# A change to a kernel

A Trainium2 kernel in raw Bass. Each change is traced through the code before it is run; then its result is given, and at the end why.

## The kernel

This version passes the check below.

~~~python
import concourse.bass as bass
from concourse import mybir
from contextlib import ExitStack
P = 128
QUAD = 32
def dlrm_tower_kernel(nc, dense, ids, tables, W1, b1, W2, b2, W3, y):
    fp32, fp32r, fp16, i32 = mybir.dt.float32, mybir.dt.float32r, mybir.dt.float16, mybir.dt.int32
    ALU = mybir.AluOpType
    ACT = mybir.ActivationFunctionType
    B, D = dense.shape
    F = len(tables)
    N = F + 1
    H1, H2 = W2.shape
    TILES = B // P
    PAIRS = TILES // 2
    PAIR_ROWS = N * (N - 1) // 2
    LANES = P // QUAD
    MQ = -(-(N - 1) // LANES)
    UNITS = 4
    UG = P // LANES // UNITS
    BANK = 512
    HC1, HC2 = H1 // P, H2 // P
    LOOKUP = (13, 16, 19, 4, 11)
    GROUPS = ((0, 1, 2, 3), (5, 6, 7, 8), (20, 21, 22, 23), (9, 10, 14, 17), (12, 15, 18), (24, 25, 26))
    NG, GROUP, NL = len(GROUPS), len(GROUPS[0]), len(LOOKUP)
    assert sorted(LOOKUP + sum(GROUPS, ())) == list(range(N)) and GROUPS[0][0] == 0
    ROWS = tables[LOOKUP[0] - 1].shape[0]
    assert all(tables[n - 1].shape[0] == ROWS for n in LOOKUP)
    LC = -(-ROWS // P)
    LP = ROWS // LC
    assert LP * LC == ROWS
    JOBS = [(0, 1), (2,), (3,), (4,)]
    JOB_OF = {x: g for g, job in enumerate(JOBS) for x in job}
    SLOT = {x: job.index(x) for job in JOBS for x in job}
    assert sorted(JOB_OF) == list(range(NL))
    NJ = len(JOBS)
    SHARE = 8
    OHB = 4
    def runs(features):
        out, a = [], 0
        while a < len(features):
            e = a + 1
            step = features[e] - features[a] if e < len(features) else 1
            while e < len(features) and step > 0 and features[e] - features[e - 1] == step:
                e += 1
            out.append((a, features[a], features[e - 1] + 1, step if e > a + 1 else 1, e - a))
            a = e
        return out
    def columns(q):
        return min(MQ, N - 1 - MQ * q)
    def rows_of_chunk(mm):
        return QUAD * sum(mm < columns(q) for q in range(LANES))
    def pair_row(n, m):
        return D + n * (2 * N - n - 1) // 2 + (m - n - 1)
    pair_runs = []
    for n in range(N - 1):
        for q in range(LANES):
            lo = max(0, n - MQ * q)
            if lo < columns(q):
                pair_runs.append((n, lo, columns(q), q))
    def uses_of(jobs):
        first = [("T", 0, k) for k in range(NG)]
        second = [("T", 1, k) for k in range(NG)]
        if not jobs:
            return first + second
        return first + [("J", 0)] + second + [("J", g) for g in range(1, NJ)]
    PRO = [("J", g) for g in range(NJ)]
    STEADY = len(uses_of(True))
    assert len(PRO) % 2 == 0 and STEADY % 2 == 0
    ctx = ExitStack()
    with ctx:
        def sb(name, shape, dt=fp32):
            return ctx.enter_context(nc.sbuf_tensor(name, shape, dt))
        def pb(name, shape):
            return ctx.enter_context(nc.psum_tensor(name, shape, fp32))
        def sem(name):
            return ctx.enter_context(nc.semaphore(name))
        ident = sb("ident", [P, P])
        ident16 = sb("ident16", [P, P], fp16)
        w_dense = sb("w_dense", [D, H1])
        w_dense2 = sb("w_dense2", [D, H1])
        w_pair = sb("w_pair", [P, MQ, H1])
        w2_sb = sb("w2_sb", [P, HC1, H2])
        w3_sb = sb("w3_sb", [P, HC2])
        b1_sb = sb("b1_sb", [P, HC1])
        b2_sb = sb("b2_sb", [P, HC2])
        stage = sb("stage", [LP, 3, LC * D])
        tab_h = sb("tab_h", [LP, NL, LC, D])
        tab_l = sb("tab_l", [LP, NL, LC, D])
        row_i = sb("row_i", [LP, LC], i32)
        row = sb("row", [LP, LC])
        ids_all = sb("ids_all", [P, TILES, F], i32)
        ids16 = sb("ids16", [P, NL, TILES], fp16)
        onehot = sb("onehot", [LP, OHB, LC, 2 * P])
        stash = sb("stash", [D, NL, 2 * P])
        idx = sb("idx", [P, 2, F], i32)
        emb = sb("emb", [P, 2, NG, GROUP, D])
        featT = sb("featT", [D, 2, P, QUAD])
        denseT = sb("denseT", [D, 2, P])
        pairs = sb("pairs", [P, MQ, P])
        h1 = sb("h1", [P, HC1, P])
        h2 = sb("h2", [P, HC2, P])
        y_sb = sb("y_sb", [P, TILES])
        ps_t = pb("ps_t", [P, 2, BANK])
        ps_g = pb("ps_g", [P, 2, UG, P])
        ps_m = pb("ps_m", [P, BANK])
        ps_id = pb("ps_id", [P, 2, 2 * P])
        s_wd, s_wp, s_w2, s_ids = sem("s_wd"), sem("s_wp"), sem("s_w2"), sem("s_ids")
        s_stage = [sem(f"s_stage{x}") for x in range(3)]
        s_gather = [[sem(f"s_gather{b}_{k}") for k in range(NG)] for b in range(2)]
        s_idx = [sem(f"s_idx{b}") for b in range(2)]
        s_dense = [sem(f"s_dense{b}") for b in range(2)]
        s_open = sem("s_open")
        s_out = sem("s_out")
        s_zero, s_zero_feat, s_ident0, s_ident, s_ident16, s_row0, s_row, s_ids16, s_wsum = (
            sem(n) for n in ("s_zero", "s_zero_feat", "s_ident0", "s_ident", "s_ident16", "s_row0", "s_row",
                             "s_ids16", "s_wsum"))
        s_tab_h, s_tab_l = sem("s_tab_h"), sem("s_tab_l")
        s_tr, s_gram, s_p1, s_p2, s_py = (sem(n) for n in ("s_tr", "s_gram", "s_p1", "s_p2", "s_py"))
        s_id, s_looked = sem("s_id"), sem("s_looked")
        s_use_v, s_use_a, s_dt = sem("s_use_v"), sem("s_use_a"), sem("s_dt")
        s_onehot, s_placed = sem("s_onehot"), sem("s_placed")
        s_gram_v, s_gram_a = sem("s_gram_v"), sem("s_gram_a")
        s_h1, s_h2, s_y = sem("s_h1"), sem("s_h2"), sem("s_y")
        block = ctx.enter_context(nc.Block())
        dense_t = dense.rearrange("(p t) d -> t p d", t=TILES)
        ids_t = ids.rearrange("(p t) f -> t p f", t=TILES)
        def unit_move(u, j, q):
            c = columns(q)
            m0 = (N - 1) * j + MQ * q
            s0 = u * UG * LANES + j
            return (pairs[QUAD * q:QUAD * (q + 1), 0:c, s0:s0 + LANES * (UG - 1) + 1:LANES]
                    .rearrange("p m g -> p g m"),
                    ps_g[QUAD * j:QUAD * (j + 1), u % 2, :, m0:m0 + c])
        def group_moves(bank, b, k):
            return [(featT[:, b, :, f0:end:step].rearrange("p s f -> p f s"),
                     ps_t[:, bank, a * P:(a + n) * P].rearrange("p (f s) -> p f s", s=P))
                    for a, f0, end, step, n in runs(GROUPS[k])]
        def stash_moves(b):
            return [(featT[:, b, :, f0:end:step].rearrange("p s f -> p f s"),
                     stash[:, a:a + n, b * P:(b + 1) * P])
                    for a, f0, end, step, n in runs(LOOKUP)]
        def job_move(bank, g):
            n = len(JOBS[g])
            return (stash[:, JOBS[g][0]:JOBS[g][0] + n, :].rearrange("p x s -> p (x s)"),
                    ps_t[:, bank, 0:n * 2 * P])
        def all_pairs(eng, pair):
            pair(0, True, True)
            with eng.Fori(1, PAIRS - 1) as i:
                pair(i, False, True)
            pair(PAIRS - 1, False, False)
        def place(use, i, jobs):
            p = uses_of(jobs).index(use)
            return p % 2, len(PRO) // 2 + STEADY // 2 * i + p // 2
        def transposed(i, b, k):
            return (2 * i + b) * NG + k + 1
        def looked_up(g, r):
            return NL * r + JOBS[g][-1] + 1
        @block.sync
        def _(sp):
            def load_tile(i, b):
                sp.dma_start(idx[:, b, :], ids_t[2 * i + b]).then_inc(s_idx[b], 16)
                sp.dma_start(emb[:, b, 0, 0, :], dense_t[2 * i + b]).then_inc(s_dense[b], 16)
            def load_table(x):
                if x >= 3:
                    sp.wait_ge(s_tab_h, x - 2)
                    sp.wait_ge(s_tab_l, x - 2)
                sp.dma_start(stage[:, x % 3, :],
                             tables[LOOKUP[x] - 1].rearrange("(p c) d -> p (c d)", c=LC)).then_inc(s_stage[x % 3], 16)
            load_tile(0, 0)
            sp.dma_start(ids_all[:], ids.rearrange("(p t) f -> p t f", t=TILES)).then_inc(s_ids, 16)
            load_table(0)
            load_table(1)
            load_tile(0, 1)
            load_table(2)
            sp.dma_start(w_dense[:], W1[0:D, :]).then_inc(s_wd, 16)
            sp.dma_start(w_dense2[:], W1[D + PAIR_ROWS:D + PAIR_ROWS + D, :]).then_inc(s_wd, 16)
            sp.wait_ge(s_zero, 1)
            for z, (n, lo, hi, q) in enumerate(pair_runs):
                if z % SHARE == 0 and 3 + z // SHARE < NL:
                    load_table(3 + z // SHARE)
                r = pair_row(n, 1 + MQ * q + lo)
                part = QUAD * q + n
                sp.dma_start(w_pair[part:part + 1, lo:hi, :],
                             W1[r:r + hi - lo, :].rearrange("(a r) h -> a r h", a=1)).then_inc(s_wp, 16)
            sp.dma_start(w2_sb[:], W2.rearrange("(c p) n -> p c n", p=P)).then_inc(s_w2, 16)
            with nc.allow_non_contiguous_dma(reason="bias and last-layer vectors, 4 bytes a partition"):
                sp.dma_start(b1_sb[:], b1.rearrange("(c p) -> p c", p=P)).then_inc(s_w2, 16)
                sp.dma_start(b2_sb[:], b2.rearrange("(c p) -> p c", p=P)).then_inc(s_w2, 16)
                sp.dma_start(w3_sb[:], W3.rearrange("(c p) o -> p (c o)", p=P)).then_inc(s_w2, 16)
            def pair(i, jobs):
                for b in range(2):
                    sp.wait_ge(s_tr, transposed(i - 1, b, NG - 1))
                    load_tile(i, b)
            with sp.Fori(1, PAIRS) as i:
                pair(i, True)
            sp.wait_ge(s_y, TILES)
            sp.dma_start(y.rearrange("(p t) o -> p (t o)", t=TILES), y_sb[:]).then_inc(s_out, 16)
            sp.wait_ge(s_out, 16)
        @block.gpsimd
        def _(pool):
            pool.memset(ident[:], 0.0).then_inc(s_ident0, 1)
            pool.wait_ge(s_ident0, 1)
            pool.affine_select(out=ident[:], in_=ident[:], compare_op=ALU.not_equal, fill=1.0, base=0,
                               pattern=[[-1, P]], channel_multiplier=1).then_inc(s_ident, 1)
            pool.iota(row_i[:], pattern=[[1, LC]], base=0, channel_multiplier=LC).then_inc(s_row0, 1)
            pool.memset(w_pair[:], 0.0).then_inc(s_zero, 1)
            def tile(i, b):
                pool.wait_ge(s_idx[b], 16 * (i + 1))
                pool.sem_inc(s_open, 1)
                for k in range(NG):
                    for x, n in enumerate(GROUPS[k]):
                        if n:
                            pool.indirect_dma_start(
                                emb[:, b, k, x, :], None, tables[n - 1][:, :],
                                bass.IndirectOffsetOnAxis(ap=idx[:, b, n - 1:n], axis=0),
                            ).then_inc(s_gather[b][k], 16)
            for b in range(2):
                tile(0, b)
            with pool.Fori(1, PAIRS) as i:
                for b in range(2):
                    tile(i, b)
        @block.vector
        def _(dve):
            nc.vector.memset(featT[:, :, :, N:QUAD], 0.0).then_inc(s_zero_feat, 1)
            dve.wait_ge(s_row0, 1)
            nc.vector.tensor_copy(row[:], row_i[:]).then_inc(s_row, 1)
            dve.wait_ge(s_ident, 1)
            nc.vector.tensor_copy(ident16[:], ident[:]).then_inc(s_ident16, 1)
            dve.wait_ge(s_ids, 16)
            for x, n in enumerate(LOOKUP):
                nc.vector.tensor_copy(ids16[:, x, :], ids_all[:, :, n - 1]).then_inc(s_ids16, 1)
            dve.wait_ge(s_row, 1)
            def one_hots(x, r):
                dve.wait_ge(s_id, NJ * r + JOB_OF[x] + 1)
                before = NL * r + x - OHB + 1 if x >= OHB else NL * (r - 1) + (x + OHB if x + OHB < NL else x) + 1
                if x >= OHB or not (isinstance(r, int) and r == 0):
                    dve.wait_ge(s_looked, before)
                for c in range(LC):
                    last = nc.vector.tensor_scalar(onehot[:, x % OHB, c, :].bitcast(fp32r), ps_id[0:LP, SLOT[x], :],
                                                   row[:, c:c + 1], None, ALU.is_equal)
                last.then_inc(s_onehot, 1)
            def evacuate(use, i, jobs):
                bank, _ = place(use, i, jobs)
                if bank:
                    return
                if use[0] == "J":
                    dve.wait_ge(s_looked, looked_up(use[1], i + 1))
                    dve.wait_ge(s_placed, 2 * (i + 1))
                    nc.vector.tensor_copy(*job_move(0, use[1])).then_inc(s_use_v, 1)
                    return
                _, b, k = use
                dve.wait_ge(s_tr, transposed(i, b, k))
                if k == 0:
                    nc.vector.tensor_copy(denseT[:, b, :], ps_t[:, 0, 0:P]).then_inc(s_dt, 1)
                for move in group_moves(0, b, k):
                    last = nc.vector.tensor_copy(*move)
                last.then_inc(s_use_v, 1)
            def gram(i, b, units):
                t = 2 * i + b
                for u in units:
                    dve.wait_ge(s_gram, t * UNITS + u + 1)
                    for j in (0, 1):
                        for q in range(LANES):
                            last = nc.vector.tensor_copy(*unit_move(u, j, q))
                    last.then_inc(s_gram_v, 1)
            for g in range(NJ):
                for x in JOBS[g]:
                    one_hots(x, 0)
                for x in JOBS[g]:
                    dve.wait_ge(s_stage[x % 3], 16 * (x // 3 + 1))
                    dve.wait_ge(s_tab_h, x + 1)
                    nc.vector.tensor_tensor(tab_l[:, x].rearrange("p c d -> p (c d)").bitcast(fp32r), stage[:, x % 3, :],
                                            tab_h[:, x].rearrange("p c d -> p (c d)"), ALU.subtract).then_inc(s_tab_l, 1)
                if g % 2:
                    dve.wait_ge(s_looked, looked_up(g - 1, 0))
                    nc.vector.tensor_copy(*job_move(0, g - 1)).then_inc(s_use_v, 1)
            dve.wait_ge(s_wd, 32)
            nc.vector.tensor_tensor(w_dense[:], w_dense[:], w_dense2[:], ALU.add).then_inc(s_wsum, 1)
            def evacuate_tile(i, b, jobs, g):
                for k in range(NG):
                    evacuate(("T", b, k), i, jobs)
                    if jobs and k % 2 == 0 and k // 2 < len(JOBS[g]):
                        one_hots(JOBS[g][k // 2], i + 1)
            def pair(i, first, jobs):
                evacuate_tile(i, 0, jobs, 0)
                if jobs:
                    one_hots(JOBS[1][0], i + 1)
                    evacuate(("J", 0), i, jobs)
                    for x in JOBS[1][1:]:
                        one_hots(x, i + 1)
                gram(i, 0, range(UNITS))
                evacuate_tile(i, 1, jobs, 2)
                if jobs:
                    evacuate(("J", 1), i, jobs)
                    for x in JOBS[3]:
                        one_hots(x, i + 1)
                gram(i, 1, (0, 1))
                if jobs:
                    evacuate(("J", 2), i, jobs)
                gram(i, 1, (2, 3))
                if jobs:
                    evacuate(("J", 3), i, jobs)
            all_pairs(dve, pair)
        @block.scalar
        def _(act):
            for x in range(NL):
                act.wait_ge(s_stage[x % 3], 16 * (x // 3 + 1))
                nc.scalar.copy(tab_h[:, x].rearrange("p c d -> p (c d)").bitcast(fp32r),
                               stage[:, x % 3, :]).then_inc(s_tab_h, 1)
                if x == JOBS[2][-1]:
                    act.wait_ge(s_looked, looked_up(1, 0))
                    nc.scalar.copy(*job_move(1, 1)).then_inc(s_use_a, 1)
            act.wait_ge(s_looked, looked_up(3, 0))
            nc.scalar.copy(*job_move(1, 3)).then_inc(s_use_a, 1)
            def evacuate(use, i, jobs):
                bank, _ = place(use, i, jobs)
                if not bank:
                    return
                if use[0] == "J":
                    act.wait_ge(s_looked, looked_up(use[1], i + 1))
                    act.wait_ge(s_placed, 2 * (i + 1))
                    nc.scalar.copy(*job_move(1, use[1])).then_inc(s_use_a, 1)
                    return
                _, b, k = use
                act.wait_ge(s_tr, transposed(i, b, k))
                if k == 0:
                    nc.scalar.copy(denseT[:, b, :], ps_t[:, 1, 0:P]).then_inc(s_dt, 1)
                for move in group_moves(1, b, k):
                    last = nc.scalar.copy(*move)
                last.then_inc(s_use_a, 1)
            def gram(i, b, units):
                t = 2 * i + b
                for u in units:
                    act.wait_ge(s_gram, t * UNITS + u + 1)
                    for j in (2, 3):
                        for q in range(LANES):
                            last = nc.scalar.copy(*unit_move(u, j, q))
                    last.then_inc(s_gram_a, 1)
            def relu1(t):
                act.wait_ge(s_p1, t + 1)
                for c in range(HC1):
                    last = nc.scalar.activation(h1[:, c, :], ps_m[:, c * P:(c + 1) * P], ACT.Relu,
                                                bias=b1_sb[:, c:c + 1])
                last.then_inc(s_h1, 1)
            def relu2(t):
                act.wait_ge(s_p2, t + 1)
                for c in range(HC2):
                    last = nc.scalar.activation(h2[:, c, :], ps_m[:, c * P:(c + 1) * P], ACT.Relu,
                                                bias=b2_sb[:, c:c + 1])
                last.then_inc(s_h2, 1)
            def take_y(t):
                act.wait_ge(s_py, t + 1)
                nc.scalar.copy(y_sb[:, bass.ds(t, 1)], ps_m[:, HC2 * P:HC2 * P + 1]).then_inc(s_y, 1)
            def pair(i, first, jobs):
                act.wait_ge(s_use_v, len(PRO) // 2 + STEADY // 2 * i)
                act.wait_ge(s_use_a, len(PRO) // 2 + STEADY // 2 * i)
                if not first:
                    act.wait_ge(s_gram, 2 * i * UNITS)
                evacuate(("T", 0, 0), i, jobs)
                evacuate(("T", 0, 1), i, jobs)
                for b in range(2):
                    for move in stash_moves(b):
                        last = nc.scalar.copy(*move)
                    last.then_inc(s_placed, 1)
                for k in range(2, NG):
                    evacuate(("T", 0, k), i, jobs)
                if not first:
                    relu1(2 * i - 1)
                    relu2(2 * i - 1)
                if jobs:
                    evacuate(("J", 0), i, jobs)
                if not first:
                    take_y(2 * i - 1)
                gram(i, 0, range(UNITS))
                for k in range(NG):
                    evacuate(("T", 1, k), i, jobs)
                if first:
                    act.wait_ge(s_w2, 64)
                relu1(2 * i)
                relu2(2 * i)
                if jobs:
                    evacuate(("J", 1), i, jobs)
                take_y(2 * i)
                gram(i, 1, (0, 1))
                if jobs:
                    evacuate(("J", 2), i, jobs)
                gram(i, 1, (2, 3))
                if jobs:
                    evacuate(("J", 3), i, jobs)
            all_pairs(act, pair)
            relu1(TILES - 1)
            relu2(TILES - 1)
            take_y(TILES - 1)
        @block.tensor
        def _(pe):
            pe.wait_ge(s_ident16, 1)
            pe.wait_ge(s_ids16, NL)
            def spread_ids(g, r):
                if g >= 1 or not (isinstance(r, int) and r == 0):
                    pe.wait_ge(s_onehot, NL * r + JOBS[g][0])
                for x in JOBS[g]:
                    for b in range(2):
                        last = nc.tensor.matmul(ps_id[:, SLOT[x], b * P:(b + 1) * P],
                                                ids16[:, x, bass.ds(2 * r + b, 1)].to_broadcast([P, P]),
                                                ident16[:], start=True, stop=True)
                last.then_inc(s_id, 1)
            def lookup(g, r, bank, freed, some=(0, 1)):
                if some[0] == 0 and not (isinstance(freed, int) and freed == 0):
                    pe.wait_ge(s_use_a if bank else s_use_v, freed)
                for x in JOBS[g][some[0]:some[-1] + 1]:
                    if isinstance(r, int) and r == 0:
                        pe.wait_ge(s_tab_h, x + 1)
                        pe.wait_ge(s_tab_l, x + 1)
                    pe.wait_ge(s_onehot, NL * r + x + 1)
                    out = ps_t[:, bank, SLOT[x] * 2 * P:(SLOT[x] + 1) * 2 * P]
                    for c in range(LC):
                        for part in (tab_h, tab_l):
                            last = nc.tensor.matmul(out, part[:, x, c, :].bitcast(fp32r),
                                                    onehot[:, x % OHB, c, :].bitcast(fp32r),
                                                    start=(c == 0 and part is tab_h),
                                                    stop=(c == LC - 1 and part is tab_l))
                    last.then_inc(s_looked, 1)
            def job(g, i, some=(0, 1)):
                bank, freed = place(("J", g), i, True)
                lookup(g, i + 1, bank, freed, some)
            def transposes(i, b, jobs, groups):
                for k in groups:
                    bank, freed = place(("T", b, k), i, jobs)
                    pe.wait_ge(s_use_a if bank else s_use_v, freed)
                    if k == 0:
                        pe.wait_ge(s_dense[b], 16 * (i + 1))
                    pe.wait_ge(s_gather[b][k], 16 * (len(GROUPS[k]) - (k == 0)) * (i + 1))
                    for x in range(len(GROUPS[k])):
                        last = nc.tensor.transpose(ps_t[:, bank, x * P:(x + 1) * P], emb[:, b, k, x, :], ident[:])
                    last.then_inc(s_tr, 1)
            def gram(i, b, units, jobs):
                t = 2 * i + b
                if units[0] == 0:
                    for k in (NG - 2, NG - 1):
                        bank, freed = place(("T", b, k), i, jobs)
                        pe.wait_ge(s_use_a if bank else s_use_v, freed + 1)
                    pe.wait_ge(s_placed, t + 1)
                    if isinstance(t, int) and t == 0:
                        pe.wait_ge(s_zero_feat, 1)
                for u in units:
                    if not isinstance(t, int) or t * UNITS + u >= 2:
                        pe.wait_ge(s_gram_v, t * UNITS + u - 1)
                        pe.wait_ge(s_gram_a, t * UNITS + u - 1)
                    for g in range(UG):
                        s0 = (u * UG + g) * LANES
                        last = nc.tensor.matmul(ps_g[:, u % 2, g, 0:LANES * (N - 1)],
                                                featT[:, b, s0:s0 + LANES, :],
                                                featT[:, b, s0:s0 + LANES, 1:N], start=True, stop=True)
                    last.then_inc(s_gram, 1)
            def layer1_ready(t):
                if isinstance(t, int) and t == 0:
                    pe.wait_ge(s_wsum, 1)
                    pe.wait_ge(s_wp, 16 * len(pair_runs))
                    pe.wait_ge(s_w2, 64)
                else:
                    pe.wait_ge(s_y, t)
                pe.wait_ge(s_dt, t + 1)
                pe.wait_ge(s_gram_v, (t + 1) * UNITS)
                pe.wait_ge(s_gram_a, (t + 1) * UNITS)
            def layer1(b, c):
                cols = slice(c * P, (c + 1) * P)
                nc.tensor.matmul(ps_m[:, cols], w_dense[:, cols], denseT[:, b, :], start=True, stop=False)
                for mm in range(MQ):
                    rows = rows_of_chunk(mm)
                    last = nc.tensor.matmul(ps_m[:, cols], w_pair[0:rows, mm, cols], pairs[0:rows, mm, :],
                                            start=False, stop=(mm == MQ - 1))
                if c == HC1 - 1:
                    last.then_inc(s_p1, 1)
            def layer1_and_transposes(t, i, b, jobs):
                transposes(i, b, jobs, (0, 1))
                layer1_ready(t)
                for c in range(HC1):
                    layer1(1 - b, c)
                    if c + 2 < NG:
                        transposes(i, b, jobs, (c + 2,))
            def layer2(t):
                pe.wait_ge(s_h1, t + 1)
                for c2 in range(HC2):
                    for c in range(HC1):
                        last = nc.tensor.matmul(ps_m[:, c2 * P:(c2 + 1) * P], w2_sb[:, c, c2 * P:(c2 + 1) * P],
                                                h1[:, c, :], start=(c == 0), stop=(c == HC1 - 1))
                last.then_inc(s_p2, 1)
            def layer3(t):
                pe.wait_ge(s_h2, t + 1)
                for c2 in range(HC2):
                    last = nc.tensor.matmul(ps_m[:, HC2 * P:HC2 * P + 1], h2[:, c2, :], w3_sb[:, c2:c2 + 1],
                                            start=(c2 == 0), stop=(c2 == HC2 - 1))
                last.then_inc(s_py, 1)
            spread_ids(0, 0)
            for g in range(NJ):
                if g + 1 < NJ:
                    spread_ids(g + 1, 0)
                lookup(g, 0, g % 2, g // 2)
            def pair(i, first, jobs):
                if jobs:
                    spread_ids(0, i + 1)
                if first:
                    transposes(i, 0, jobs, range(NG))
                else:
                    layer1_and_transposes(2 * i - 1, i, 0, jobs)
                if jobs:
                    job(0, i, (0,))
                    spread_ids(1, i + 1)
                if not first:
                    layer2(2 * i - 1)
                if jobs:
                    job(0, i, (1,))
                if not first:
                    layer3(2 * i - 1)
                gram(i, 0, range(UNITS), jobs)
                if jobs:
                    spread_ids(2, i + 1)
                layer1_and_transposes(2 * i, i, 1, jobs)
                if jobs:
                    job(1, i, (0,))
                    spread_ids(3, i + 1)
                layer2(2 * i)
                if jobs:
                    job(1, i, (1,))
                layer3(2 * i)
                gram(i, 1, (0, 1), jobs)
                if jobs:
                    job(2, i)
                gram(i, 1, (2, 3), jobs)
                if jobs:
                    job(3, i)
            all_pairs(pe, pair)
            layer1_ready(TILES - 1)
            for c in range(HC1):
                layer1(1, c)
            layer2(TILES - 1)
            layer3(TILES - 1)
_F = 26
_INS = (['r_dense_features', 'ids'] + [f'tbl_{f}' for f in range(_F)]
        + ['W_top1', 'b_top1', 'W_top2', 'b_top2', 'W_top3'])
def kernel(**inputs):
    import numpy as _np
    import concourse.bacc as _bacc
    from concourse import mybir as _mybir
    from concourse.bass_utils import run_bass_kernel_spmd as _run
    nc = _bacc.Bacc("TRN2", target_bir_lowering=False, num_devices=1)
    arrays, args = {}, []
    for name in _INS:
        a = _np.ascontiguousarray(inputs[name])
        arrays[f"in_{name}_dram"] = a
        args.append(nc.dram_tensor(f"in_{name}_dram", a.shape, _mybir.dt.from_np(a.dtype), kind="ExternalInput").ap())
    batch = inputs['r_dense_features'].shape[0]
    out = nc.dram_tensor("out_0_dram", (batch, 1), _mybir.dt.float32, kind="ExternalOutput").ap()
    dlrm_tower_kernel(nc, args[0], args[1], args[2:2 + _F], *args[2 + _F:], out)
    r = _run(nc, [arrays], core_ids=[0])
    return r.results[0]["out_0_dram"]
~~~

## The check

Each version is built for the chip and then run in the instruction-level simulator with its race detector on. The run must end, and the outputs must be finite and agree with the reference within bounds. A version can fail by a data race, a semaphore race, a deadlock, NaN or inf, wrong values, a read of memory that it has not written, or a refusal by the build. The simulator fills memory that was never written with NaN and refuses most reads of bytes that still belong to an earlier tile.

## Change 1, to the kernel above

~~~diff
--- before.py
+++ after.py
@@ -16,6 +16,7 @@
     PAIR_ROWS = N * (N - 1) // 2
     LANES = P // QUAD
     MQ = -(-(N - 1) // LANES)
+    Z = MQ + 1
     UNITS = 4
     UG = P // LANES // UNITS
     BANK = 512
@@ -48,8 +49,6 @@
         return out
     def columns(q):
         return min(MQ, N - 1 - MQ * q)
-    def rows_of_chunk(mm):
-        return QUAD * sum(mm < columns(q) for q in range(LANES))
     def pair_row(n, m):
         return D + n * (2 * N - n - 1) // 2 + (m - n - 1)
     pair_runs = []
@@ -79,12 +78,14 @@
         ident16 = sb("ident16", [P, P], fp16)
         w_dense = sb("w_dense", [D, H1])
         w_dense2 = sb("w_dense2", [D, H1])
-        w_pair = sb("w_pair", [P, MQ, H1])
+        w1_h = sb("w1_h", [P, Z, H1])
+        w1_l = sb("w1_l", [P, Z, H1])
         w2_sb = sb("w2_sb", [P, HC1, H2])
         w3_sb = sb("w3_sb", [P, HC2])
         b1_sb = sb("b1_sb", [P, HC1])
         b2_sb = sb("b2_sb", [P, HC2])
-        stage = sb("stage", [LP, 3, LC * D])
+        early = sb("early", [P, 3 * LC * D])
+        stage = early[0:LP, :].rearrange("p (x c) -> p x c", x=3)
         tab_h = sb("tab_h", [LP, NL, LC, D])
         tab_l = sb("tab_l", [LP, NL, LC, D])
         row_i = sb("row_i", [LP, LC], i32)
@@ -96,10 +97,12 @@
         idx = sb("idx", [P, 2, F], i32)
         emb = sb("emb", [P, 2, NG, GROUP, D])
         featT = sb("featT", [D, 2, P, QUAD])
-        denseT = sb("denseT", [D, 2, P])
-        pairs = sb("pairs", [P, MQ, P])
-        h1 = sb("h1", [P, HC1, P])
-        h2 = sb("h2", [P, HC2, P])
+        z_raw = early[:, 0:Z * 2 * P].rearrange("p (z s) -> p z s", z=Z)
+        z_h = sb("z_h", [P, Z, 2 * P])
+        z_l = sb("z_l", [P, Z, 2 * P])
+        h1 = early[:, Z * 2 * P:(Z + HC1) * 2 * P].rearrange("p (c s) -> p c s", c=HC1)
+        h2 = sb("h2", [P, HC2, 2 * P])
+        w_pair = featT[:, 1].rearrange("p s f -> p (s f)")[:, 0:MQ * H1].rearrange("p (m h) -> p m h", m=MQ)
         y_sb = sb("y_sb", [P, TILES])
         ps_t = pb("ps_t", [P, 2, BANK])
         ps_g = pb("ps_g", [P, 2, UG, P])
@@ -115,21 +118,23 @@
         s_zero, s_zero_feat, s_ident0, s_ident, s_ident16, s_row0, s_row, s_ids16, s_wsum = (
             sem(n) for n in ("s_zero", "s_zero_feat", "s_ident0", "s_ident", "s_ident16", "s_row0", "s_row",
                              "s_ids16", "s_wsum"))
+        s_w1_h, s_w1_l, s_zero_z = sem("s_w1_h"), sem("s_w1_l"), sem("s_zero_z")
         s_tab_h, s_tab_l = sem("s_tab_h"), sem("s_tab_l")
         s_tr, s_gram, s_p1, s_p2, s_py = (sem(n) for n in ("s_tr", "s_gram", "s_p1", "s_p2", "s_py"))
         s_id, s_looked = sem("s_id"), sem("s_looked")
         s_use_v, s_use_a, s_dt = sem("s_use_v"), sem("s_use_a"), sem("s_dt")
         s_onehot, s_placed = sem("s_onehot"), sem("s_placed")
         s_gram_v, s_gram_a = sem("s_gram_v"), sem("s_gram_a")
+        s_z_h, s_z_l = sem("s_z_h"), sem("s_z_l")
         s_h1, s_h2, s_y = sem("s_h1"), sem("s_h2"), sem("s_y")
         block = ctx.enter_context(nc.Block())
         dense_t = dense.rearrange("(p t) d -> t p d", t=TILES)
         ids_t = ids.rearrange("(p t) f -> t p f", t=TILES)
-        def unit_move(u, j, q):
+        def unit_move(b, u, j, q):
             c = columns(q)
             m0 = (N - 1) * j + MQ * q
-            s0 = u * UG * LANES + j
-            return (pairs[QUAD * q:QUAD * (q + 1), 0:c, s0:s0 + LANES * (UG - 1) + 1:LANES]
+            s0 = b * P + u * UG * LANES + j
+            return (z_raw[QUAD * q:QUAD * (q + 1), 0:c, s0:s0 + LANES * (UG - 1) + 1:LANES]
                     .rearrange("p m g -> p g m"),
                     ps_g[QUAD * j:QUAD * (j + 1), u % 2, :, m0:m0 + c])
         def group_moves(bank, b, k):
@@ -156,6 +161,13 @@
             return (2 * i + b) * NG + k + 1
         def looked_up(g, r):
             return NL * r + JOBS[g][-1] + 1
+        def z_raw_free(eng, i, b):
+            if isinstance(i, int) and i == 0:
+                eng.wait_ge(s_tab_h, NL)
+                eng.wait_ge(s_tab_l, NL)
+            else:
+                eng.wait_ge(s_z_h, 2 * i + b - 1)
+                eng.wait_ge(s_z_l, 2 * i + b - 1)
         @block.sync
         def _(sp):
             def load_tile(i, b):
@@ -194,7 +206,7 @@
                     load_tile(i, b)
             with sp.Fori(1, PAIRS) as i:
                 pair(i, True)
-            sp.wait_ge(s_y, TILES)
+            sp.wait_ge(s_y, PAIRS)
             sp.dma_start(y.rearrange("(p t) o -> p (t o)", t=TILES), y_sb[:]).then_inc(s_out, 16)
             sp.wait_ge(s_out, 16)
         @block.gpsimd
@@ -222,7 +234,7 @@
                     tile(i, b)
         @block.vector
         def _(dve):
-            nc.vector.memset(featT[:, :, :, N:QUAD], 0.0).then_inc(s_zero_feat, 1)
+            nc.vector.memset(featT[:, 0, :, N:QUAD], 0.0).then_inc(s_zero_feat, 1)
             dve.wait_ge(s_row0, 1)
             nc.vector.tensor_copy(row[:], row_i[:]).then_inc(s_row, 1)
             dve.wait_ge(s_ident, 1)
@@ -252,18 +264,26 @@
                 _, b, k = use
                 dve.wait_ge(s_tr, transposed(i, b, k))
                 if k == 0:
-                    nc.vector.tensor_copy(denseT[:, b, :], ps_t[:, 0, 0:P]).then_inc(s_dt, 1)
+                    z_raw_free(dve, i, b)
+                    nc.vector.tensor_copy(z_raw[:, MQ, b * P:(b + 1) * P], ps_t[:, 0, 0:P]).then_inc(s_dt, 1)
                 for move in group_moves(0, b, k):
                     last = nc.vector.tensor_copy(*move)
                 last.then_inc(s_use_v, 1)
             def gram(i, b, units):
                 t = 2 * i + b
+                if units[0] == 0:
+                    z_raw_free(dve, i, b)
                 for u in units:
                     dve.wait_ge(s_gram, t * UNITS + u + 1)
                     for j in (0, 1):
                         for q in range(LANES):
-                            last = nc.vector.tensor_copy(*unit_move(u, j, q))
+                            last = nc.vector.tensor_copy(*unit_move(b, u, j, q))
                     last.then_inc(s_gram_v, 1)
+            def split(i, b):
+                cols = slice(b * P, (b + 1) * P)
+                dve.wait_ge(s_z_h, 2 * i + b + 1)
+                nc.vector.tensor_tensor(z_l[:, :, cols].bitcast(fp32r), z_raw[:, :, cols], z_h[:, :, cols],
+                                        ALU.subtract).then_inc(s_z_l, 1)
             for g in range(NJ):
                 for x in JOBS[g]:
                     one_hots(x, 0)
@@ -275,6 +295,11 @@
                 if g % 2:
                     dve.wait_ge(s_looked, looked_up(g - 1, 0))
                     nc.vector.tensor_copy(*job_move(0, g - 1)).then_inc(s_use_v, 1)
+            dve.wait_ge(s_tab_l, NL)
+            for mm in range(MQ):
+                for q in range(LANES):
+                    if mm == columns(q):
+                        nc.vector.memset(z_raw[QUAD * q:QUAD * (q + 1), mm:MQ, :], 0.0).then_inc(s_zero_z, 1)
             dve.wait_ge(s_wd, 32)
             nc.vector.tensor_tensor(w_dense[:], w_dense[:], w_dense2[:], ALU.add).then_inc(s_wsum, 1)
             def evacuate_tile(i, b, jobs, g):
@@ -284,6 +309,14 @@
                         one_hots(JOBS[g][k // 2], i + 1)
             def pair(i, first, jobs):
                 evacuate_tile(i, 0, jobs, 0)
+                if first:
+                    dve.wait_ge(s_wsum, 1)
+                    dve.wait_ge(s_w1_h, 2)
+                    nc.vector.tensor_tensor(w1_l[:, MQ, :].bitcast(fp32r), w_dense[:], w1_h[:, MQ, :], ALU.subtract)
+                    nc.vector.tensor_tensor(w1_l[:, 0:MQ, :].bitcast(fp32r), w_pair, w1_h[:, 0:MQ, :],
+                                            ALU.subtract).then_inc(s_w1_l, 1)
+                    dve.wait_ge(s_w1_l, 1)
+                    nc.vector.memset(featT[:, 1, :, N:QUAD], 0.0).then_inc(s_zero_feat, 1)
                 if jobs:
                     one_hots(JOBS[1][0], i + 1)
                     evacuate(("J", 0), i, jobs)
@@ -295,10 +328,12 @@
                     evacuate(("J", 1), i, jobs)
                     for x in JOBS[3]:
                         one_hots(x, i + 1)
+                split(i, 0)
                 gram(i, 1, (0, 1))
                 if jobs:
                     evacuate(("J", 2), i, jobs)
                 gram(i, 1, (2, 3))
+                split(i, 1)
                 if jobs:
                     evacuate(("J", 3), i, jobs)
             all_pairs(dve, pair)
@@ -325,33 +360,52 @@
                 _, b, k = use
                 act.wait_ge(s_tr, transposed(i, b, k))
                 if k == 0:
-                    nc.scalar.copy(denseT[:, b, :], ps_t[:, 1, 0:P]).then_inc(s_dt, 1)
+                    z_raw_free(act, i, b)
+                    nc.scalar.copy(z_raw[:, MQ, b * P:(b + 1) * P], ps_t[:, 1, 0:P]).then_inc(s_dt, 1)
                 for move in group_moves(1, b, k):
                     last = nc.scalar.copy(*move)
                 last.then_inc(s_use_a, 1)
             def gram(i, b, units):
                 t = 2 * i + b
+                if units[0] == 0:
+                    z_raw_free(act, i, b)
                 for u in units:
                     act.wait_ge(s_gram, t * UNITS + u + 1)
                     for j in (2, 3):
                         for q in range(LANES):
-                            last = nc.scalar.copy(*unit_move(u, j, q))
+                            last = nc.scalar.copy(*unit_move(b, u, j, q))
                     last.then_inc(s_gram_a, 1)
-            def relu1(t):
-                act.wait_ge(s_p1, t + 1)
-                for c in range(HC1):
-                    last = nc.scalar.activation(h1[:, c, :], ps_m[:, c * P:(c + 1) * P], ACT.Relu,
-                                                bias=b1_sb[:, c:c + 1])
+            def move_stash(b):
+                for move in stash_moves(b):
+                    last = nc.scalar.copy(*move)
+                last.then_inc(s_placed, 1)
+            def split(i, b):
+                t = 2 * i + b
+                cols = slice(b * P, (b + 1) * P)
+                if isinstance(i, int) and i == 0:
+                    act.wait_ge(s_zero_z, 1)
+                else:
+                    act.wait_ge(s_p1, 2 * i)
+                act.wait_ge(s_dt, t + 1)
+                act.wait_ge(s_gram_v, (t + 1) * UNITS)
+                act.wait_ge(s_gram_a, (t + 1) * UNITS)
+                nc.scalar.copy(z_h[:, :, cols].bitcast(fp32r), z_raw[:, :, cols]).then_inc(s_z_h, 1)
+            def relu1(i, half):
+                act.wait_ge(s_p1, 2 * i + half + 1)
+                for c in range(HC1 // 2):
+                    c1 = HC1 // 2 * half + c
+                    last = nc.scalar.activation(h1[:, c1, :], ps_m[:, c * 2 * P:(c + 1) * 2 * P], ACT.Relu,
+                                                bias=b1_sb[:, c1:c1 + 1])
                 last.then_inc(s_h1, 1)
-            def relu2(t):
-                act.wait_ge(s_p2, t + 1)
+            def relu2(i):
+                act.wait_ge(s_p2, i + 1)
                 for c in range(HC2):
-                    last = nc.scalar.activation(h2[:, c, :], ps_m[:, c * P:(c + 1) * P], ACT.Relu,
+                    last = nc.scalar.activation(h2[:, c, :], ps_m[:, c * 2 * P:(c + 1) * 2 * P], ACT.Relu,
                                                 bias=b2_sb[:, c:c + 1])
                 last.then_inc(s_h2, 1)
-            def take_y(t):
-                act.wait_ge(s_py, t + 1)
-                nc.scalar.copy(y_sb[:, bass.ds(t, 1)], ps_m[:, HC2 * P:HC2 * P + 1]).then_inc(s_y, 1)
+            def take_y(i):
+                act.wait_ge(s_py, i + 1)
+                nc.scalar.copy(y_sb[:, bass.ds(2 * i, 2)], ps_m[:, 0:2]).then_inc(s_y, 1)
             def pair(i, first, jobs):
                 act.wait_ge(s_use_v, len(PRO) // 2 + STEADY // 2 * i)
                 act.wait_ge(s_use_a, len(PRO) // 2 + STEADY // 2 * i)
@@ -359,39 +413,47 @@
                     act.wait_ge(s_gram, 2 * i * UNITS)
                 evacuate(("T", 0, 0), i, jobs)
                 evacuate(("T", 0, 1), i, jobs)
-                for b in range(2):
-                    for move in stash_moves(b):
-                        last = nc.scalar.copy(*move)
-                    last.then_inc(s_placed, 1)
-                for k in range(2, NG):
+                move_stash(0)
+                if not first:
+                    move_stash(1)
+                for k in range(2, NG - 1):
                     evacuate(("T", 0, k), i, jobs)
                 if not first:
-                    relu1(2 * i - 1)
-                    relu2(2 * i - 1)
-                if jobs:
-                    evacuate(("J", 0), i, jobs)
-                if not first:
-                    take_y(2 * i - 1)
+                    relu1(i - 1, 0)
+                evacuate(("T", 0, NG - 1), i, jobs)
+                if first:
+                    act.wait_ge(s_wsum, 1)
+                    nc.scalar.copy(w1_h[:, MQ, :].bitcast(fp32r), w_dense[:]).then_inc(s_w1_h, 1)
+                    act.wait_ge(s_wp, 16 * len(pair_runs))
+                    nc.scalar.copy(w1_h[:, 0:MQ, :].bitcast(fp32r), w_pair).then_inc(s_w1_h, 1)
+                    act.wait_ge(s_w1_l, 1)
+                    move_stash(1)
+                else:
+                    relu1(i - 1, 1)
                 gram(i, 0, range(UNITS))
-                for k in range(NG):
+                split(i, 0)
+                for k in range(NG - 2):
                     evacuate(("T", 1, k), i, jobs)
+                if not first:
+                    relu2(i - 1)
+                for k in (NG - 2, NG - 1):
+                    evacuate(("T", 1, k), i, jobs)
+                if jobs:
+                    evacuate(("J", 1), i, jobs)
                 if first:
                     act.wait_ge(s_w2, 64)
-                relu1(2 * i)
-                relu2(2 * i)
-                if jobs:
-                    evacuate(("J", 1), i, jobs)
-                take_y(2 * i)
+                else:
+                    take_y(i - 1)
                 gram(i, 1, (0, 1))
-                if jobs:
-                    evacuate(("J", 2), i, jobs)
                 gram(i, 1, (2, 3))
+                split(i, 1)
                 if jobs:
                     evacuate(("J", 3), i, jobs)
             all_pairs(act, pair)
-            relu1(TILES - 1)
-            relu2(TILES - 1)
-            take_y(TILES - 1)
+            for half in range(2):
+                relu1(PAIRS - 1, half)
+            relu2(PAIRS - 1)
+            take_y(PAIRS - 1)
         @block.tensor
         def _(pe):
             pe.wait_ge(s_ident16, 1)
@@ -441,8 +503,8 @@
                         bank, freed = place(("T", b, k), i, jobs)
                         pe.wait_ge(s_use_a if bank else s_use_v, freed + 1)
                     pe.wait_ge(s_placed, t + 1)
-                    if isinstance(t, int) and t == 0:
-                        pe.wait_ge(s_zero_feat, 1)
+                    if isinstance(t, int) and t < 2:
+                        pe.wait_ge(s_zero_feat, t + 1)
                 for u in units:
                     if not isinstance(t, int) or t * UNITS + u >= 2:
                         pe.wait_ge(s_gram_v, t * UNITS + u - 1)
@@ -453,44 +515,36 @@
                                                 featT[:, b, s0:s0 + LANES, :],
                                                 featT[:, b, s0:s0 + LANES, 1:N], start=True, stop=True)
                     last.then_inc(s_gram, 1)
-            def layer1_ready(t):
-                if isinstance(t, int) and t == 0:
-                    pe.wait_ge(s_wsum, 1)
-                    pe.wait_ge(s_wp, 16 * len(pair_runs))
-                    pe.wait_ge(s_w2, 64)
-                else:
-                    pe.wait_ge(s_y, t)
-                pe.wait_ge(s_dt, t + 1)
-                pe.wait_ge(s_gram_v, (t + 1) * UNITS)
-                pe.wait_ge(s_gram_a, (t + 1) * UNITS)
-            def layer1(b, c):
+            def layer1(i, c):
+                half, slot = divmod(c, HC1 // 2)
+                if slot == 0:
+                    if half:
+                        pe.wait_ge(s_h1, 2 * i + 1)
+                    elif not isinstance(i, int) or i:
+                        pe.wait_ge(s_y, i)
+                    pe.wait_ge(s_z_h, 2 * i + 2)
+                    pe.wait_ge(s_z_l, 2 * i + 2)
                 cols = slice(c * P, (c + 1) * P)
-                nc.tensor.matmul(ps_m[:, cols], w_dense[:, cols], denseT[:, b, :], start=True, stop=False)
-                for mm in range(MQ):
-                    rows = rows_of_chunk(mm)
-                    last = nc.tensor.matmul(ps_m[:, cols], w_pair[0:rows, mm, cols], pairs[0:rows, mm, :],
-                                            start=False, stop=(mm == MQ - 1))
-                if c == HC1 - 1:
+                products = [(w, z, zz) for zz in range(Z) for w, z in ((w1_h, z_h), (w1_h, z_l), (w1_l, z_h))]
+                for k, (w, z, zz) in enumerate(products):
+                    last = nc.tensor.matmul(ps_m[:, slot * 2 * P:(slot + 1) * 2 * P], w[:, zz, cols].bitcast(fp32r),
+                                            z[:, zz, :].bitcast(fp32r), start=(k == 0), stop=(k == len(products) - 1))
+                if slot == HC1 // 2 - 1:
                     last.then_inc(s_p1, 1)
-            def layer1_and_transposes(t, i, b, jobs):
-                transposes(i, b, jobs, (0, 1))
-                layer1_ready(t)
+            def layer2(i, c2):
+                if c2 == 0:
+                    pe.wait_ge(s_h1, 2 * i + 2)
                 for c in range(HC1):
-                    layer1(1 - b, c)
-                    if c + 2 < NG:
-                        transposes(i, b, jobs, (c + 2,))
-            def layer2(t):
-                pe.wait_ge(s_h1, t + 1)
-                for c2 in range(HC2):
-                    for c in range(HC1):
-                        last = nc.tensor.matmul(ps_m[:, c2 * P:(c2 + 1) * P], w2_sb[:, c, c2 * P:(c2 + 1) * P],
-                                                h1[:, c, :], start=(c == 0), stop=(c == HC1 - 1))
-                last.then_inc(s_p2, 1)
-            def layer3(t):
-                pe.wait_ge(s_h2, t + 1)
-                for c2 in range(HC2):
-                    last = nc.tensor.matmul(ps_m[:, HC2 * P:HC2 * P + 1], h2[:, c2, :], w3_sb[:, c2:c2 + 1],
-                                            start=(c2 == 0), stop=(c2 == HC2 - 1))
+                    last = nc.tensor.matmul(ps_m[:, c2 * 2 * P:(c2 + 1) * 2 * P], w2_sb[:, c, c2 * P:(c2 + 1) * P],
+                                            h1[:, c, :], start=(c == 0), stop=(c == HC1 - 1))
+                if c2 == HC2 - 1:
+                    last.then_inc(s_p2, 1)
+            def layer3(i):
+                pe.wait_ge(s_h2, i + 1)
+                for b in range(2):
+                    for c2 in range(HC2):
+                        last = nc.tensor.matmul(ps_m[:, b:b + 1], h2[:, c2, b * P:(b + 1) * P], w3_sb[:, c2:c2 + 1],
+                                                start=(c2 == 0), stop=(c2 == HC2 - 1))
                 last.then_inc(s_py, 1)
             spread_ids(0, 0)
             for g in range(NJ):
@@ -500,42 +554,53 @@
             def pair(i, first, jobs):
                 if jobs:
                     spread_ids(0, i + 1)
-                if first:
-                    transposes(i, 0, jobs, range(NG))
-                else:
-                    layer1_and_transposes(2 * i - 1, i, 0, jobs)
+                transposes(i, 0, jobs, (0, 1))
+                if not first:
+                    layer1(i - 1, 0)
+                transposes(i, 0, jobs, (2, 3))
+                if not first:
+                    layer1(i - 1, 1)
+                transposes(i, 0, jobs, range(4, NG))
                 if jobs:
                     job(0, i, (0,))
+                if not first:
+                    layer1(i - 1, 2)
+                if jobs:
                     spread_ids(1, i + 1)
-                if not first:
-                    layer2(2 * i - 1)
-                if jobs:
                     job(0, i, (1,))
                 if not first:
-                    layer3(2 * i - 1)
+                    layer1(i - 1, 3)
                 gram(i, 0, range(UNITS), jobs)
                 if jobs:
                     spread_ids(2, i + 1)
-                layer1_and_transposes(2 * i, i, 1, jobs)
-                if jobs:
-                    job(1, i, (0,))
+                transposes(i, 1, jobs, (0, 1))
+                if not first:
+                    layer2(i - 1, 0)
+                transposes(i, 1, jobs, (2, 3))
+                if not first:
+                    layer2(i - 1, 1)
+                transposes(i, 1, jobs, range(4, NG))
+                if jobs:
+                    job(1, i)
                     spread_ids(3, i + 1)
-                layer2(2 * i)
-                if jobs:
-                    job(1, i, (1,))
-                layer3(2 * i)
+                if not first:
+                    layer3(i - 1)
                 gram(i, 1, (0, 1), jobs)
                 if jobs:
                     job(2, i)
                 gram(i, 1, (2, 3), jobs)
                 if jobs:
                     job(3, i)
+                if first:
+                    pe.wait_ge(s_w1_h, 2)
+                    pe.wait_ge(s_w1_l, 1)
+                    pe.wait_ge(s_w2, 64)
             all_pairs(pe, pair)
-            layer1_ready(TILES - 1)
             for c in range(HC1):
-                layer1(1, c)
-            layer2(TILES - 1)
-            layer3(TILES - 1)
+                layer1(PAIRS - 1, c)
+            for c2 in range(HC2):
+                layer2(PAIRS - 1, c2)
+            layer3(PAIRS - 1)
 _F = 26
 _INS = (['r_dense_features', 'ids'] + [f'tbl_{f}' for f in range(_F)]
         + ['W_top1', 'b_top1', 'W_top2', 'b_top2', 'W_top3'])
~~~

### Trace

1. Hunks in order.
- `Z = MQ + 1`; `rows_of_chunk` removed.
- `w1_h`, `w1_l`, `z_h`, `z_l` are new. `stage`, `z_raw` and `h1` are views of `early`; `w_pair` is a view of `featT[:, 1]`.
- New semaphores `s_w1_h`, `s_w1_l`, `s_zero_z`, `s_z_h`, `s_z_l`.
- `unit_move` writes `z_raw`; `z_raw_free` is added; sync waits `s_y >= PAIRS`.
- DVE: split `featT` memsets, `z_raw` memset, `w1_l`, `split`.
- ACT: `move_stash`, `split`, `w1_h`, per-pair relus; `evacuate` of J0 and J2 dropped.
- PE: layer 1 as three fp32r products, per-pair layers, new order, weight waits at the end of pair 0.

2. Numbers. N=27, MQ=7, Z=8, columns 7,7,7,5, NG=6, STEADY=16. D is inferred as 128 from the full-partition transposes; HC1=4 follows from the old `c + 2 < NG` loop and the 512-column bank, HC2=2 from the call `layer2(i - 1, 1)` and the bank. `ROWS` is not printed, so LC is unknown. `h1` ends at element 3072 of `early`, which holds 384·LC, so LC ≥ 8 is needed; a table of about 1000 rows gives LP=125, LC=8 and an exact fit. `w_pair` takes 3584 of 4096 elements.

3. Space with LC=8, KiB per partition: ident 0.75, `w_dense` pair 4, `w1` 32, `w2_sb` 4, `early` 12, `tab` 40, `onehot` 32, `stash` 5, `emb` 24, `featT` 32, `z` 16, `h2` 2, `idx` 0.2: about 204, plus TILES·118 bytes. The Trainium skill, "SBUF — State Buffer", gives about 208 KiB usable on trn2. In bytes: 768+4096+32768+4096+32+12288+40960+64+32768+5120+208+24576+32768+16384+2048 = 208944 against about 212,800, leaving about 3,900. TILES=32 needs 3776 and fits; TILES=64 does not. B is not printed, so this stays open.

4. Dropped evacuations. Positions: tile 0 at 0–5, J0 at 6, tile 1 at 7–12, J1 13, J2 14, J3 15. J0 and J2 are bank 0, where ACT's `if not bank: return` did nothing. No increment is lost. Without jobs, tile 1 sits at 6–11 and k=0 falls to DVE.

5. `w_pair` inside `featT[:, 1]`. Pool memset, then `s_zero`, then DMAs, then ACT `s_wp` wait and copy, DVE `s_w1_h >= 2` and subtract with `s_w1_l`. Who writes `featT[:, 1]` first? ACT's `move_stash(1)` follows `act.wait_ge(s_w1_l, 1)`, as do its tile-1 moves. DVE's memset and tile-1 moves follow `dve.wait_ge(s_w1_l, 1)`. Features 0–26 come from groups and stash, 27–31 from the memset, awaited by `s_zero_feat >= 2` at t=1. Every stale weight is overwritten. The un-incremented `w1_l[:, MQ]` write precedes the incremented one in DVE's FIFO.

6. `early` reuse. All five stage DMAs were awaited by their readers; `s_tab_l >= 5` implies `s_tab_h >= 5` through DVE's own wait. The memset runs once (mm=5, q=3): partitions 96–127, chunks 5–6. Pair-0 writers wait on both counts in `z_raw_free`. Coverage: gram copies fill q=0..2 chunks 0–6 and q=3 chunks 0–4, the dense copy fills chunk 7, both halves. `h1` is first written in pair 1, all four chunks before `s_h1 >= 2i+2`.

7. Is `z_raw` overwritten while a split reads it? Tile (i,b) half was read by split t=2(i−1)+b, which brings the counts to 2i+b−1, the wait value. i=1: b=0 waits 1, b=1 waits 2. Each semaphore has one incrementer. ACT split waits `s_dt`, `s_gram_v`, `s_gram_a` for tile t. `s_dt` has two incrementers (DVE b=0, ACT b=1): could ACT's b=1 increment meet the wait for b=0? ACT's `split(i,0)` precedes its evacuation of tile 1, and DVE's next increment needs PE pair i+1, behind position 7 being freed. In the last pair DVE does both. The count is unambiguous.

8. `z_h`, `z_l` against layer 1. `act.wait_ge(s_p1, 2 * i)` is met at the end of `layer1(i-1, 3)`; DVE's write follows via `s_z_h`. PE reads after counts 2i+2. Closed on both sides.

9. `ps_m`. Half 0 waits `s_y >= i−1`... for argument i it waits `s_y >= i`, i.e. `take_y(i-1)` done; for argument 0 nothing precedes. Half 1 waits `s_h1 >= 2i+1`, layer 2 `2i+2`, layer 3 `s_h2`. Groups in the bank run one after another, so a later `start` clears only bits of a finished group; the Trainium skill, "PSUM — Partial Sum Buffer", states that data stays. `h1` rewrite by `relu1(i,0)` follows `s_p1`, after layer 2 on PE and ACT's earlier `s_p2` wait. `h2` rewrite follows `take_y`'s `s_py` wait. `relu1(0,·)` in pair 1 follows `s_w2 >= 64` in pair 0.

10. Deadlock, pair 0. PE transposes 0–5, job 0 (needs position 4 freed by DVE, one-hots 0 and 1 inside `evacuate_tile`), `spread_ids(1)` needs `s_onehot >= 7`, supplied before DVE's `s_w1_h` wait. ACT needs `s_wsum` (DVE prologue) and `s_wp` (sync; tables 3 and 4 need only early `s_tab` counts). DVE J0 waits `s_placed >= 2`, given after `s_w1_l`, which DVE gave earlier. Gram 0 then proceeds. ACT `split(0,0)` precedes tile-1 evacuations and needs `s_zero_z`, `s_dt` and the gram copies. DVE `split(0,0)` comes after `one_hots` of JOBS[3], needing `spread_ids(3)` after `job(1)`, which needs position 11 from ACT and one-hot 2; none needs `s_z_l`. `spread_ids(2)` needs one-hot 2, issued before DVE's gram.

11. Deadlock, pair i ≥ 1. `layer1(i-1,0)` needs both splits and `take_y(i-2)` from pair i−1, all before waits on PE pair i. ACT's top wait needs J3 evacuated, after `job(3)`. ACT order: T1, stash, T3, `relu1` half 0, T5, half 1. PE reaches `layer1(·,1)` after T2, T3 (needs T0, T1 freed); T5 needs T3 freed, done before the relu. `layer1(·,2)` gets `s_h1`; `layer1(·,3)` follows `job(0,(1,))`. Tile 1: ACT holds k=0,2,4; `relu2` comes after k=2, and PE's `layer2(·,1)` precedes k=4, needing only k=0,1 freed. `layer3` precedes J1's successor `take_y`. Last pair: ACT k=1,3, `relu2`, k=5; PE k=5 needs k=3 freed. DVE's `z_raw_free(i,1)` needs earlier splits only. No cycle.

12. Stash against jobs: J writes wait `s_placed >= 2(i+1)`; ACT's J1, J3 likewise. `move_stash(1)` rewrites `featT[:, 1]` after `s_gram >= 2i·UNITS`.

13. Legality and values. fp32r operands are written through fp32r views; moving width 256, K=128. `early` holds DMA data and fp32 only. Zero weight rows meet finite z. The dropped l·l term is tiny. `y_sb` columns 2i, 2i+1 match tiles 2i+b.

14. No race, cycle or unwritten read is found. The riskiest new access is `move_stash(1)` over `w_pair`, closed by `act.wait_ge(s_w1_l, 1)`. The residual risk is a space refusal, dependent on unprinted sizes. The forecast is a pass.

Verdict before the run: it passes the check (chance of passing: 70 in 100).

### Result

The version passed the check.

## Why change 1 passed

A near version failed with a data race:

~~~text
RaceCondition: Single-core race (core 0)
WRITE(early) without proper synchronization with prior op READ(early) which is DVE instruction #54, but this WRITE is only synchronized with DVE instructions through #45.
Prior Instruction I-547 : DVE TensorTensor wait:S[s_tab_h]>=5 out=[dt.float32r@tab_l_set+4096:[[5120, 125], [1, 1024]]] in=[dt.float32@early_set+1024:[[3072, 125], [1, 1024]], dt.float32@tab_h_set+4096:[[5120, 125], [1, 1024]]] op=AluOpType.subtract  update:S[s_tab_l]++1
Current Instruction I-550 : DVE Memset out=[dt.float32@early_set+296192:[[3072, 32], [1, 512]]] mode=Const constant=0  update:S[s_zero_z]++1
~~~

From that version to this one (the hunks that bear on the fault; 6 others are left out):

~~~diff
--- before.py
+++ after.py
@@ -162,4 +162,11 @@
         def looked_up(g, r):
             return NL * r + JOBS[g][-1] + 1
+        def z_raw_free(eng, i, b):
+            if isinstance(i, int) and i == 0:
+                eng.wait_ge(s_tab_h, NL)
+                eng.wait_ge(s_tab_l, NL)
+            else:
+                eng.wait_ge(s_z_h, 2 * i + b - 1)
+                eng.wait_ge(s_z_l, 2 * i + b - 1)
         @block.sync
         def _(sp):
@@ -286,4 +296,5 @@
                     dve.wait_ge(s_looked, looked_up(g - 1, 0))
                     nc.vector.tensor_copy(*job_move(0, g - 1)).then_inc(s_use_v, 1)
+            dve.wait_ge(s_tab_l, NL)
             for mm in range(MQ):
                 for q in range(LANES):
~~~

The change packs three uses into `early`: `stage`, then `z_raw` and `h1`. The tightest point is the hand-over from `stage` to `z_raw` on DVE. The memset `z_raw[QUAD * q:QUAD * (q + 1), mm:MQ, :]` runs once (q=3, mm=5): partitions 96–127, elements 1280–1791. The subtract for table x=4 reads `stage[:, 1, :]`, elements 1024–2047 of partitions 0–124. The two overlap on partitions 96–124.

The near version's message names this pair: I-547 reads `early_set+1024` and updates `s_tab_l`; I-550 writes `early_set+296192` (96·3072+1280) with no wait, synchronised only through DVE #45 while the read is #54. The rule comes from the message: for the race detector, program order on DVE does not order a write after an earlier read. `dve.wait_ge(s_tab_l, NL)` supplies it, since the count 5 arrives only when I-547 completes, and that subtract itself waited for `s_tab_h>=5`, covering the ACT reads. `z_raw_free` at i=0 gives the dense and gram copies the same guard; the near version lacked `z_raw_free` too, but its message reports only the memset, so their failure without it is not shown.

In the original kernel `stage` was its own tensor, rewritten only by DMAs behind `s_tab_h` and `s_tab_l` waits. The Trainium skill, "VectorE: DVE Perf Modes", measures same-engine read-after-write only, so harm on a chip from this write-after-read is unsettled.

The trace in hindsight. The forecast was right. Step 6 decided it: `s_tab_l >= 5` precedes the memset on partitions 96–127, chunks 5–6. Step 14 ranked `move_stash(1)` riskiest, while the observed race lay at that memset. Step 6 gave the right counts but did not quote the deciding line `dve.wait_ge(s_tab_l, NL)`. Step 9's first words, "waits `s_y >= i−1`", were corrected in place to `s_y >= i`. Steps 2 and 3 rested on unprinted shapes; the message confirms LP=125, LC·D=1024 and a row of 3072. The pass settles the space doubt. Step 5 leaned on DVE queue order for the un-incremented `w1_l[:, MQ, :]` write; the checker accepted it.

To carry over. When a change turns a staging tensor into a view shared with a later buffer, find the last reader of the old view on each engine and check that each engine's first writer of the new view is ordered after it by a wait that covers that reader or, on the reader's own engine, by a wait or an explicit drain, even when both run on the same engine.
